# Decoder layer: Toeplitz mixing, self and cross attention, routed experts, feed-forward

A Trainium2 kernel in raw Bass, and a series of changes to it. Each change is traced through the code, then its result is given.

Each pass of `Fori(0, PAIRS)` handles two batch rows, and `schedule()` interleaves one `stream(j)` per row, the second running 14 steps behind the first. Every engine block walks the same `steps` list and emits its own share: TensorE fills the PSUM buffers `psA`, `psB`, `psO` and `psM`, VectorE and ScalarE drain them, `pool` splits values into bf16 pieces and computes reciprocal roots, and `sp` issues DMAs. `number` adds up, from `marks`, `units` and `misc_names`, how many increments each semaphore should have had after each step. `value(pair, name, n)` turns such a count into a threshold: `pair * total[name]`, plus any amount in `PRIME`, plus `n`. Inside the loop the engines are ordered through such thresholds, so the counted increments must equal the issued ones.

## The inputs

The reference program's inputs, by name, type and shape:

~~~text
x: float32 [8, 256, 128]
ctx_1024: float32 [8, 64, 128]
L0_attn_A_log: float32 [128, 16]
L0_attn_W_B: float32 [16, 128]
L0_attn_W_C: float32 [128, 16]
L0_attn_D_skip: float32 [128]
L0_attn_log_dt: float32 [128]
L0_attn_W_in: float32 [256, 128]
L0_attn_b_in: float32 [256]
L0_attn_W_out: float32 [128, 128]
L0_attn_b_out: float32 [128]
L0_attn_ln_g: float32 [128]
L0_attn_ln_b: float32 [128]
L0_xattn_w_q: float32 [128, 128]
L0_xattn_w_k: float32 [128, 128]
L0_xattn_w_v: float32 [128, 128]
L0_xattn_w_o: float32 [128, 128]
L0_xattn_b_q: float32 [128]
L0_xattn_b_k: float32 [128]
L0_xattn_b_v: float32 [128]
L0_xattn_b_o: float32 [128]
L0_ffn_q_w: float32 [128, 128]
L0_ffn_q_b: float32 [128]
L0_ffn_k_w: float32 [128, 64]
L0_ffn_k_b: float32 [64]
L0_ffn_v_w: float32 [128, 64]
L0_ffn_v_b: float32 [64]
L0_ffn_o_w: float32 [128, 128]
L0_ffn_o_b: float32 [128]
L0_ffn_router_w: float32 [128, 8]
L0_ffn_router_b: float32 [8]
L0_ffn_w1: float32 [8, 128, 256]
L0_ffn_b1: float32 [8, 256]
L0_ffn_w2: float32 [8, 256, 128]
L0_ffn_b2: float32 [8, 128]
L1_attn_w_q: float32 [128, 128]
L1_attn_w_k: float32 [128, 32]
L1_attn_w_v: float32 [128, 32]
L1_attn_w_o: float32 [128, 128]
L1_attn_g: float32 [128]
L1_xattn_Wq: float32 [128, 128]
L1_xattn_bq: float32 [128]
L1_xattn_Wk: float32 [32, 128]
L1_xattn_bk: float32 [32]
L1_xattn_Wv: float32 [32, 128]
L1_xattn_bv: float32 [32]
L1_xattn_Wo: float32 [128, 128]
L1_xattn_bo: float32 [128]
L1_ffn_w1: float32 [128, 512]
L1_ffn_b1: float32 [512]
L1_ffn_w2: float32 [512, 128]
L1_ffn_b2: float32 [128]
~~~

## The kernel

This version passes the check below. Parts that the changes do not touch are left out, as marked.

~~~python
from contextlib import ExitStack
import numpy as np
import concourse.bass as bass
import concourse.mybir as mybir
F32 = mybir.dt.float32
BF16 = mybir.dt.bfloat16
ALU = mybir.AluOpType
ACT = mybir.ActivationFunctionType
AX = mybir.AxisListType
B, S, D, C = 8, 256, 128, 64
T = S // 128
PAIRS = B // 2
H = 16
NS = 16
E = 8
MS = 2
DEN = 8
LN_EPS = 1e-5
RMS_EPS = float(np.finfo(np.float32).eps)
LAYERS = {
    "x0": dict(d=8, W=64, HB=2, KG=8, scale=8.0 ** -0.5, cross=True),
    "s0": dict(d=4, W=32, HB=4, KG=4, scale=0.5, cross=False),
# ... lines 23 to 25 left out
Q_PARTS = ((0, 1, 3), (3, 2, 2), (4, 1, 1))
K_PARTS = ((2, 1, 3), (0, 5, 2), (1, 1, 1))
A_BANKS, B_BANKS, P_SLOTS = 2, 2, 8
W_COLS = [("win", 256), ("wb", 16), ("wout", 128),
# ... lines 30 to 36 left out
R_COLS = [("bout", 128), ("x0bq", 256), ("x0bk", 128), ("x0bv", 128), ("x0bo", 128),
# ... lines 38 to 40 left out
T_COLS = [("rf", 16), ("qcos", 16), ("qsin", 16), ("kcos", 8), ("ksin", 8)]
def columns(table):
    at, out = 0, {}
    for name, width in table:
        out[name] = (at, at + width)
        at += width
    return out, at
W_AT, W_N = columns(W_COLS)
R_AT, R_N = columns(R_COLS)
T_AT, T_N = columns(T_COLS)
class Step:
    def __init__(self, kind, L=None, j=0, q=0):
        self.kind, self.L, self.j, self.q = kind, L, j, q
def stream(j):
    out = [Step(k, "m", j) for k in ("T1", "T2", "T3", "T4", "T5", "T6")]
    def attention(L):
        out.extend([Step("P1", L, j), Step("P2", L, j), Step("P3", L, j)])
        out.extend(Step("A", L, j, q) for q in range(4))
        out.append(Step("N", L, j))
        out.extend(Step(k, L, j, q) for k, q in
                   (("S", 0), ("S", 1), ("V", 0), ("S", 2), ("V", 1), ("S", 3), ("V", 2), ("V", 3)))
        out.extend([Step("F1", L, j), Step("F2", L, j), Step("F3", L, j)])
# ... lines 63 to 70 left out
    out.append(Step("H", "s0", j, E - 1))
    attention("s1")
    attention("x1")
    out.extend([Step("P1", "f", j), Step("G", "f", j, 0), Step("G", "f", j, 1), Step("H", "f", j, 0)])
    return out
LEAD = 14
def schedule():
    first, second = stream(0), stream(1)
    out = [Step("C", "x0"), Step("C", "x1")] + first[:LEAD]
    for n in range(len(second)):
        out.append(second[n])
        if n + LEAD < len(first):
            out.append(first[n + LEAD])
    return out
def misc_names(s):
    L = LAYERS.get(s.L, {})
# ... lines 87 to 92 left out
    if s.kind == "C":
        return ["kv", "kT"]
    if s.kind == "R2":
        return ["cT", "cb"]
    if s.kind in ("T1", "T2", "T3", "T4", "T5", "T6", "P1", "P2", "F1", "F2", "F3", "R1"):
        return ["m"]
    return []
def units(s):
    cross = s.L in LAYERS and LAYERS[s.L]["cross"]
    if s.kind == "A":
        return (1 if cross else 4), 0
    if s.kind == "S":
        return 0, (1 if cross else 4)
    if s.kind == "G":
        return 0, 1
    if s.kind == "H":
        return 1, 0
    return 0, 0
def marks(s):
    out = {}
    cross = s.L in LAYERS and LAYERS[s.L]["cross"]
    if s.kind in ("T1", "P1"):
        twice = 2 if s.kind == "T1" or s.L == "s1" else 1
        out.update(stats_ready=twice, rstd_ready=twice, xn_ready=1)
    if s.kind == "P2" and s.L == "x1":
        out["qk_ready"] = 1
    if s.kind == "C" and s.L == "x1":
        out["qk_ready"] = 1
    if s.kind in ("P3", "C"):
        out["split_done"] = 1
    if s.kind == "P3" and not cross:
        out["qblk_loaded"] = 64
    if s.kind == "N":
        out["max_in_slots"] = 1
        if not cross:
            out["mrow_loaded"] = 64
    if s.kind == "T5":
        out["y_ready"] = 1
    if s.kind in ("T6", "F3", "R2") or (s.kind == "H" and s.L == "f"):
        if not (s.kind == "F3" and s.L == "s0"):
            out["base_ready"] = 1
    if s.kind == "F1":
        out[f"ot_drained{s.j}"] = 1
    if s.kind == "V":
        out["p_used"] = 1 if cross else 4
    if s.kind == "R1":
        out.update(logits_ready=1, router_exp=1, gates_ready=1)
    if s.kind == "H" and s.L == "f":
        out["stored"] = 16
    return out
def number(steps):
    k = a = b = 0
    total, per_bank, where_p = {}, [0, 0], []
    for s in steps:
        s.misc = {}
        for name in misc_names(s):
            bank = k % 2
            per_bank[bank] += 1
            s.misc[name] = (bank, per_bank[bank])
            k += 1
        na, nb = units(s)
        s.a, s.b = a, b
        a += na
        b += nb
        for name, n in marks(s).items():
            total[name] = total.get(name, 0) + n
        s.after = dict(total)
    for s in steps:
        if s.kind == "S":
            v = next(x for x in steps if (x.kind, x.L, x.j, x.q) == ("V", s.L, s.j, s.q))
            where_p += [(s.b + n, "p_used", v.after["p_used"]) for n in range(units(s)[1])]
        if s.kind == "G":
            h = next(x for x in steps if (x.kind, x.L, x.j, x.q) == ("H", s.L, s.j, s.q if s.L == "s0" else 0))
            where_p.append((s.b, "a_filled", h.a + 1))
    total.update(a_filled=a, a_drained=a, b_filled=b, b_drained=b)
    for m in range(2):
        total[f"misc_filled{m}"] = total[f"misc_drained{m}"] = per_bank[m]
    return total, {unit: (name, n) for unit, name, n in where_p}
DVE_STEPS, POOL_STEPS, ACT_STEPS = 179, 72, 0
def decoder(nc, x_in, ctx_in, w_in, w1_in, w2_in, b2_in, fw1_in, fw2_in, wc_in, rows_in, rope_in, flip_in, out):
    steps = schedule()
    total, p_release = number(steps)
    total.update(dve_step=DVE_STEPS, pool_step=POOL_STEPS, act_step=ACT_STEPS, x_loaded0=16, x_loaded1=16, ctx_loaded=48)
    PRIME = dict(a_drained=A_BANKS, b_drained=B_BANKS, p_used=16, a_filled=16)
    with ExitStack() as ctx:
        def sb(name, shape, dt=F32):
            return ctx.enter_context(nc.sbuf_tensor(name, shape, dt))
        def both(name, shape, dt=F32):
            return [sb(f"{name}{j}", shape, dt) for j in range(2)]
        def sem(name):
            return ctx.enter_context(nc.semaphore(name))
        W = sb("W", [128, W_N])
        w1 = sb("w1", [128, E * 2 * 128])
        w2 = sb("w2", [128, E * 2 * D])
        fw1 = sb("fw1", [128, 512])
        fw2 = sb("fw2", [128, 4 * D])
        b2 = sb("b2", [128, D])
        wc = sb("wc", [128, D])
        rows = sb("rows", [128, R_N])
        rope = sb("rope", [128, T_N])
        identb = sb("identb", [128, 128], BF16)
        minus_half = sb("minus_half", [128, T])
        zero = sb("zero", [128, 1])
        wait_carrier = sb("wait_carrier", [128, 1])
        ln_eps = sb("ln_eps", [128, T])
        rms_eps = sb("rms_eps", [128, T])
        dt = sb("dt", [128, 8])
        toep = sb("toep", [128, NS, S])
        x = both("x", [128, T, D])
        base = both("base", [128, T, D])
        xn = both("xn", [128, T, D])
        xn2 = both("xn2", [128, T, D])
        xnT = both("xnT", [128, S])
        stats = both("stats", [128, T, 6])
        mv = both("mv", [128, T, 2])
        ms = both("ms", [128, T])
        veps = both("veps", [128, T])
        rstd = both("rstd", [128, T])
        xpT = both("xpT", [128, S])
        zs = both("zs", [128, S])
        bdiag = [sb("bdiag", [128, T, NS * 32 + 32])] * 2
        xm = both("xm", [128, S])
        y1 = both("y1", [128, S])
        y2 = both("y2", [128, S])
        qf = both("qf", [128, T, 128])
        qt1 = [y1[j][:, :].rearrange("p (t c) -> p t c", t=T) for j in range(2)]
        qt2 = [y2[j][:, :].rearrange("p (t c) -> p t c", t=T) for j in range(2)]
        kf = both("kf", [128, T, 64])
        qres = [sb("qres", [128, 256])] * 2
        qs = {32: both("qs32_", [128, T * H, 32], BF16), 64: both("qs64_", [128, T * H, 64], BF16)}
        ks = {"s0": both("ks_s0", [128, T * H, 32], BF16), "s1": both("ks_s1", [128, T * 4, 64], BF16)}
        QT = both("QT", [128, 8, S], BF16)
        QM = QT
        KT = both("KT", [128, 4, S], BF16)
        qblk = {"s0": both("qblk_s0", [128, H, S], BF16), "s1": both("qblk_s1", [128, H, S], BF16)}
        vp = {"s0": both("vp_s0", [128, T * H * 32 + 160]), "s1": both("vp_s1", [128, T * 8 * 32 + 160])}
        nmax = both("nmax", [128, T, H])
        ots = both("ots", [128, 2, S])
# ... lines 231 to 245 left out
        yout = both("yout", [128, T, D])
        ctxk = sb("ctxk", [128, 2, C])
        ctxp = sb("ctxp", [128, 2, 2, C])
        ckf = sb("ckf", [128, 128])
        ck1 = sb("ck1", [128, 32])
        ck2 = sb("ck2", [128, 32])
        ck3 = sb("ck3", [128, 32])
        cres = sb("cres", [128, 128])
        kx = {"x0": sb("kx0", [128, 16, 64], BF16), "x1": sb("kx1", [128, 8, 64], BF16)}
        kblk = {"x0": both("kblk0", [128, 8, 128], BF16), "x1": both("kblk1", [128, 4, 128], BF16)}
        vx = {"x0": both("vx0", [128, 8, 32]), "x1": both("vx1", [128, 8, 32])}
        P = sb("P", [128, P_SLOTS, 2, S])
        psA = ctx.enter_context(nc.psum_tensor("psA", [128, A_BANKS, 512], F32))
        psB = ctx.enter_context(nc.psum_tensor("psB", [128, B_BANKS, 512], F32))
        psO = ctx.enter_context(nc.psum_tensor("psO", [128, 2, 2, S], F32))
        psM = ctx.enter_context(nc.psum_tensor("psM", [128, 2, 512], F32))
        decay = nc.dram_tensor("decay_rows", [NS, 128 + S], F32, kind="Internal").ap()
        names = ["a_filled", "a_drained", "b_filled", "b_drained", "p_used",
                 "stats_ready", "rstd_ready", "xn_ready", "qk_ready", "split_done", "qblk_loaded",
                 "mrow_loaded", "max_in_slots", "y_ready", "base_ready",
                 "logits_ready", "router_exp", "gates_ready", "stored", "ctx_loaded", "dve_step", "pool_step", "act_step"]
        sems = {n: sem(n) for n in names}
        (a_filled, a_drained, b_filled, b_drained, p_used, stats_ready, rstd_ready, xn_ready, qk_ready,
         split_done, qblk_loaded, mrow_loaded, max_in_slots, y_ready, base_ready,
         logits_ready, router_exp, gates_ready, stored, ctx_loaded,
         dve_step, pool_step, act_step) = (sems[n] for n in names)
        misc_filled = [sem(f"misc_filled{m}") for m in range(2)]
        misc_drained = [sem(f"misc_drained{m}") for m in range(2)]
        x_loaded = [sem(f"x_loaded{j}") for j in range(2)]
        ot_drained = [sem(f"ot_drained{j}") for j in range(2)]
        weights_loaded = sem("weights_loaded")
        weights2_loaded = sem("weights2_loaded")
        presets_done = sem("presets_done")
        eps_set = sem("eps_set")
        ident_ready = sem("ident_ready")
        dt_clipped = sem("dt_clipped")
        rates_ready = sem("rates_ready")
        logs_ready = sem("logs_ready")
        decay_terms = sem("decay_terms")
        decay_mean = sem("decay_mean")
        decay_row = sem("decay_row")
        decay_stored = sem("decay_stored")
        toep_loaded = sem("toep_loaded")
        flip_loaded = sem("flip_loaded")
        toep_flipped = sem("toep_flipped")
        toep_ready = sem("toep_ready")
        dt_sum = sem("dt_sum")
        dt_mean = sem("dt_mean")
        def value(pair, name, n):
            assert PRIME.get(name, 0) + n >= 0, name
            return pair * total[name] + (PRIME.get(name, 0) + n)
        def wc_(name):
            a, b = W_AT[name]
            return W[:, a:b]
        def row(name):
            a, b = R_AT[name]
            return rows[:, a:b]
        def tab(name):
            a, b = T_AT[name]
            return rope[:, a:b]
        def parts(tile, d, which):
            first, step, n = which
            v = tile[:, :, MS:MS + 6 * d].rearrange("p h (s d) -> p h s d", d=d)
            return v[:, :, first:first + (n - 1) * step + 1:step, :]
        def value_view(tile, G, half, lo, hi):
            v = tile[:, half * 144:half * 144 + G * 256].rearrange("p (g c e) -> p g c e", c=8, e=32)
            return v[:, :, 0:4, lo:hi]
        def bf(m):
            return psM[:, m, :].bitcast(BF16)
        presets = [0]
        block = ctx.enter_context(nc.Block())
        @block.sync
        def _(sp):
            sp.dma_start(W[:, :], w_in).then_inc(weights_loaded, 16)
            sp.dma_start(rows[:, :], rows_in.partition_broadcast(128)).then_inc(weights_loaded, 16)
            sp.dma_start(rope[:, :], rope_in).then_inc(weights_loaded, 16)
            sp.dma_start(wc[:, :], wc_in).then_inc(weights_loaded, 16)
            sp.dma_start(y2[0][:, 0:128], flip_in).then_inc(flip_loaded, 16)
            sp.wait_ge(presets_done, 1)
            sp.dma_start(decay[:, 0:128], y1[0][0:NS, 0:128]).then_inc(decay_stored, 16)
            sp.wait_ge(decay_row, NS // 2)
            sp.dma_start(decay[:, 128:128 + S].unsqueeze(0), P[0:1, :, :, :].rearrange("p a b s -> p (a b) s")).then_inc(decay_stored, 16)
            sp.wait_ge(decay_stored, 32)
            sp.dma_start(toep[:, :, :], bass.AP(decay.tensor, 1, [[1, 128], [128 + S, NS], [1, S]])).then_inc(toep_loaded, 16)
            with sp.Fori(0, PAIRS) as pair:
                sp.wait_ge(a_drained, value(pair, "a_drained", 0))
                for j in range(2):
                    sp.dma_start(x[j][:, :, :], x_in[pair * 2 + j].rearrange("(t p) d -> p t d", p=128)).then_inc(x_loaded[j], 16)
                sp.dma_start(ctxk[:, :, :], ctx_in[:, pair, :, :]).then_inc(ctx_loaded, 16)
                for a in range(2):
                    sp.dma_start(ctxp[:, :, a, :], ctx_in[:, pair, :, :]).then_inc(ctx_loaded, 16)
                for s in steps:
                    L = LAYERS.get(s.L)
                    if s.kind in ("P3", "N") and not L["cross"]:
                        HB, wd = L["HB"], L["W"]
                        halves = H // HB // 4
                        view = qblk[s.L][s.j][:, :, :].rearrange("p (g a) s -> p g a s", a=HB)
                        for n in range(halves):
                            m, c = s.misc[f"q{n}"]
                            sp.wait_ge(misc_drained[m], value(pair, f"misc_drained{m}", c))
                            for a in range(HB):
                                lo = wd * a
                                if s.kind == "P3":
                                    sp.dma_start(view[lo:lo + wd, 4 * n:4 * n + 4, a, :],
                                                 QT[s.j][lo:lo + wd, 4 * n:4 * n + 4, :]).then_inc(qblk_loaded, 16)
                                else:
                                    sp.dma_start(view[lo:lo + MS, 4 * n:4 * n + 4, a, :],
                                                 QM[s.j][lo:lo + MS, 4 * n:4 * n + 4, :]).then_inc(mrow_loaded, 16)
                    if s.kind == "H" and s.L == "f":
                        sp.wait_ge(a_drained, value(pair, "a_drained", s.a + 1))
                        sp.dma_start(out[pair * 2 + s.j].rearrange("(t p) d -> p t d", p=128), yout[s.j][:, :, :]).then_inc(stored, 16)
            sp.wait_ge(stored, total["stored"] * PAIRS)
        @block.gpsimd
        def _(pool):
            pool.memset(minus_half[:, :], -0.5).then_inc(eps_set, 1)
            pool.memset(ln_eps[:, :], LN_EPS).then_inc(eps_set, 1)
            pool.memset(rms_eps[:, :], RMS_EPS).then_inc(eps_set, 1)
            pool.memset(zero[:, :], 0.0).then_inc(eps_set, 1)
            pool.wait_ge(eps_set, 4)
            def preset(ap, v):
                presets[0] += 1
                pool.memset(ap, v).then_inc(presets_done, 1)
            preset(y1[0][:, :], 0.0)
            for j in range(2):
                for t in (qs[32][j], qs[64][j], ks["s0"][j], ks["s1"][j], qblk["s0"][j], qblk["s1"][j],
                          kblk["x0"][j], kblk["x1"][j], vx["x0"][j], vx["x1"][j], on4[j], gate[j]):
                    preset(t[:, :, :], 0.0)
                for t in (vp["s0"][j], vp["s1"][j]):
                    preset(t[:, :], 0.0)
            for t in (bdiag[0], kx["x0"], kx["x1"]):
                preset(t[:, :, :], 0.0)
            pool.wait_ge(presets_done, presets[0])
            for j in range(2):
                for t in (ks["s0"][j], ks["s1"][j]):
                    preset(t[:, :, 0:MS], 1.0)
                for half in range(2):
                    preset(value_view(vp["s0"][j], 4, half, DEN, DEN + 1), 1.0)
                    preset(value_view(vp["s1"][j], 2, half, DEN, DEN + 1), 1.0)
            for t in (kx["x0"], kx["x1"]):
                preset(t[:, :, 0:MS], 1.0)
            for half in range(2):
                pool.wait_ge(presets_done, presets[0])
                for j in range(2):
                    for name in ("x0", "x1"):
                        lo = 16 * half + DEN
                        preset(vx[name][j][64 * half:64 * half + 64, :, lo:lo + 1], 1.0)
            pool.wait_ge(presets_done, presets[0])
            pool.memset(dt[:, 4:5], 0.0).then_inc(a_drained, PRIME["a_drained"])
            pool.memset(dt[:, 5:6], 0.0).then_inc(b_drained, PRIME["b_drained"])
            pool.memset(dt[:, 6:7], 0.0).then_inc(p_used, PRIME["p_used"])
            pool.memset(dt[:, 7:8], 0.0).then_inc(a_filled, PRIME["a_filled"])
            with pool.Fori(0, PAIRS) as pair:
                done = [0]
                def mark(ins):
                    done[0] += 1
                    ins.then_inc(pool_step, 1)
                def settle():
                    pool.wait_ge(pool_step, value(pair, "pool_step", done[0]))
                def split(src, tile, d, which, rest, blank=None):
                    n = src.shape[1]
                    p1, p2, p3 = (parts(tile, d, w) for w in which)
                    a = src.unsqueeze(2)
                    nought = zero[:, :].unsqueeze(2).unsqueeze(3).broadcast_to([128, n, 3, d])
                    mark(pool.tensor_tensor(p1, a.broadcast_to([128, n, 3, d]), nought, ALU.subtract))
                    if blank is not None:
                        mark(pool.memset(blank, 0.0))
                    settle()
                    mark(pool.tensor_tensor(rest, src, p1[:, :, 0, :], ALU.subtract))
                    mark(pool.tensor_tensor(p2, a.broadcast_to([128, n, 2, d]), p1[:, :, 0:2, :], ALU.subtract))
                    settle()
                    return pool.tensor_tensor(p3[:, :, 0, :], rest, p2[:, :, 0, :], ALU.subtract)
                def rsqrt(s, j, k, src, eps):
                    n = s.after["stats_ready"] - marks(s)["stats_ready"] + k
                    pool.wait_ge(stats_ready, value(pair, "stats_ready", n))
                    mark(pool.tensor_tensor(veps[j][:, :], src, eps[:, :], ALU.add))
                    settle()
                    pool.tensor_tensor(rstd[j][:, :], veps[j][:, :], minus_half[:, :], ALU.pow).then_inc(rstd_ready, 1)
                for s in steps:
                    j = s.j
                    d = LAYERS[s.L]["d"] if s.L in LAYERS else 0
                    if s.kind in ("T1", "P1"):
                        rsqrt(s, j, 1, mv[j][:, :, 1], ln_eps)
                        if s.kind == "T1":
                            rsqrt(s, j, 2, mv[j][:, :, 1], ln_eps)
                        if s.L == "s1":
                            rsqrt(s, j, 2, ms[j][:, :], rms_eps)
                    if s.kind == "C":
# ... lines 433 to 441 left out
                    if s.kind == "P3":
                        p2 = next(y for y in steps if (y.kind, y.L, y.j) == ("P2", s.L, j))
                        if s.L in ("x1",):
                            pool.wait_ge(qk_ready, value(pair, "qk_ready", p2.after["qk_ready"]))
# ... lines 446 to 478 left out
        def _(act):
# ... lines 480 to 484 left out
            act.wait_ge(weights_loaded, 64)
            act.activation(dt[:, 0:1], wc_("logdt"), ACT.Exp).then_inc(decay_terms, 1)
            act.activation(xm[0][:, 0:NS], wc_("alog"), ACT.Exp).then_inc(decay_terms, 1)
            act.wait_ge(logs_ready, 1)
            for s_ in range(NS):
                act.activation(toep[:, s_, :], row("iota"), ACT.Exp, scale=xm[1][:, s_:s_ + 1]).then_inc(decay_terms, 1)
            with act.Fori(0, PAIRS) as pair:
                def free(s, name):
                    m, c = s.misc[name]
                    act.wait_ge(misc_filled[m], value(pair, f"misc_filled{m}", c))
                    return m
                def claim(unit):
                    last = unit - P_SLOTS
                    back = 0
                    if last < 0:
                        last = max(k for k in range(total["b_filled"]) if k % P_SLOTS == unit % P_SLOTS)
                        back = 1
                    name, n = p_release[last]
                    act.wait_ge(sems[name], value(pair, name, n - back * total[name]))
                    act.wait_ge(b_filled, value(pair, "b_filled", unit + 1))
                    return unit % P_SLOTS
                for s in steps:
# ... lines 507 to 522 left out
                    if s.kind == "P3" and not LAYERS[s.L]["cross"]:
                        m = free(s, "k")
                        KG = LAYERS[s.L]["KG"]
                        act.copy(KT[j][:, 0:KG, :], bf(m)[:, 0:KG * S]).then_inc(misc_drained[m], 1)
                    if s.kind == "S":
                        for n in range(units(s)[1]):
                            p = claim(s.b + n)
                            act.activation(P[:, p, :, :].rearrange("p a s -> p (a s)"), psB[:, (s.b + n) % B_BANKS, :], ACT.Exp,
                                           scale=LAYERS[s.L]["scale"]).then_inc(b_drained, 1)
                    if s.kind == "G":
                        p = claim(s.b)
                        bias = wc_("b1") if s.L == "s0" else wc_("fb1")
                        for f in range(2):
                            n = 2 * s.q + f
                            ins = act.activation(P[:, p, f, :], psB[:, s.b % B_BANKS, f * S:f * S + S], ACT.Gelu, bias=bias[:, n:n + 1])
                        ins.then_inc(b_drained, 1)
                    if s.kind == "F1":
                        v = next(y for y in steps if (y.kind, y.L, y.j, y.q) == ("V", s.L, j, 3))
                        act.wait_ge(p_used, value(pair, "p_used", v.after["p_used"]))
                        act.copy(ots[j][:, :, :].rearrange("p u s -> p (u s)"), psO[:, j, :, :].rearrange("p u s -> p (u s)")).then_inc(ot_drained[j], 1)
                    if s.kind == "F2":
                        m = free(s, "m")
# ... lines 545 to 555 left out
        def _(dve):
            dve.wait_ge(weights_loaded, 64)
            dve.tensor_copy(identb[:, :], wc_("ident")).then_inc(ident_ready, 1)
            dve.wait_ge(decay_terms, 2)
            dve.tensor_scalar(dt[:, 1:2], dt[:, 0:1], 1e-4, 1.0, ALU.max, ALU.min).then_inc(dt_clipped, 1)
            dve.wait_ge(dt_clipped, 1)
            dve.tensor_scalar(xm[1][:, 0:NS], xm[0][:, 0:NS], dt[:, 1:2], -1.0, ALU.mult, ALU.mult).then_inc(rates_ready, 1)
            dve.wait_ge(rates_ready, 1)
            dve.tensor_scalar(xm[1][:, 0:NS], xm[1][:, 0:NS], float(np.log(1e-8)), float(np.log1p(-1e-8)), ALU.max, ALU.min).then_inc(logs_ready, 1)
            dve.wait_ge(dt_sum, 1)
            dve.tensor_copy(dt[:, 2:3], psM[:, 0, 0:1]).then_inc(dt_mean, 1)
            for n in range(NS // 2):
                dve.wait_ge(decay_mean, n + 1)
# ... lines 569 to 573 left out
            with dve.Fori(0, PAIRS) as pair:
                done = [0]
                def mark(ins):
                    done[0] += 1
                    ins.then_inc(dve_step, 1)
                def settle():
                    dve.wait_ge(dve_step, value(pair, "dve_step", done[0]))
                def filled(s, name="m"):
                    m, c = s.misc[name]
                    dve.wait_ge(misc_filled[m], value(pair, f"misc_filled{m}", c))
                    return m
                def drained(s, name="m"):
                    m, c = s.misc[name]
                    dve.wait_ge(misc_drained[m], value(pair, f"misc_drained{m}", c))
# ... lines 588 to 617 left out
                for s in steps:
                    j = s.j
                    L = LAYERS.get(s.L)
                    d = L["d"] if L else 0
                    if s.kind in ("T1", "P1"):
                        if s.kind == "T1":
                            dve.wait_ge(x_loaded[j], value(pair, f"x_loaded{j}", 16))
                        elif prev[j].kind == "H":
                            dve.wait_ge(a_drained, value(pair, "a_drained", prev[j].a + 1))
                        else:
                            drained(prev[j], "cb" if prev[j].kind == "R2" else "m")
# ... lines 629 to 635 left out
                    if s.kind == "T3":
# ... lines 637 to 639 left out
                        dve.tensor_scalar(bdiag[j][:, :, 0:NS * 33:33], psM[:, m, 0:T * NS].rearrange("p (t s) -> p t s", t=T),
                                          dt[:, 2:3], None, ALU.mult).then_inc(misc_drained[m], 1)
                    if s.kind == "T5":
                        m = filled(s)
# ... lines 644 to 734 left out
                    if s.kind in ("P3", "N"):
                        if s.kind == "N":
                            q = qs[L["W"]][j]
                            nm = nmax[j][:, :, :].rearrange("p t h -> p (t h)")
                            last_a = [y for y in steps if (y.kind, y.L, y.j) == ("A", s.L, j)][-1]
                            dve.wait_ge(a_drained, value(pair, "a_drained", last_a.a + units(last_a)[0]))
                            mark(dve.tensor_copy(q[:, :, 0], nm))
                            settle()
# ... lines 743 to 747 left out
                    if s.kind == "A":
                        for n in range(units(s)[0]):
                            dve.wait_ge(a_filled, value(pair, "a_filled", s.a + n + 1))
                            ps = psA[:, (s.a + n) % A_BANKS, :]
                            if L["cross"]:
                                dve.tensor_reduce(nmax[j][:, :, 4 * s.q:4 * s.q + 4],
                                                  ps.rearrange("p (t h c) -> p t h c", t=T, c=C), AX.X, ALU.max,
                                                  negate=True).then_inc(a_drained, 1)
                            else:
                                h = 4 * s.q + n
                                dve.tensor_reduce(nmax[j][:, :, h], ps.rearrange("p (t c) -> p t c", t=T), AX.X, ALU.max,
                                                  negate=True).then_inc(a_drained, 1)
                    if s.kind == "F1":
                        m = filled(s)
# ... lines 762 to 825 left out
                    if s.kind == "H":
                        dve.wait_ge(a_filled, value(pair, "a_filled", s.a + 1))
                        ps = psA[:, s.a % A_BANKS, :]
                        if s.L == "s0":
                            if prev[j].kind == "R2":
                                drained(prev[j], "cb")
                            else:
                                dve.wait_ge(a_drained, value(pair, "a_drained", prev[j].a + 1))
                            for t in range(T):
                                ins = dve.scalar_tensor_tensor(x[j][:, t, :], ps[:, t * D:t * D + D], gate[j][:, t, s.q:s.q + 1],
                                                               x[j][:, t, :], ALU.mult, ALU.add)
                                if t == 0:
                                    mark(ins)
                            ins.then_inc(a_drained, 1)
                            prev[j] = s
                        else:
                            dve.wait_ge(base_ready, value(pair, "base_ready", s.after["base_ready"]))
                            dve.wait_ge(stored, value(pair, "stored", 0))
                            dve.tensor_tensor(yout[j][:, :, :].rearrange("p t d -> p (t d)"), ps[:, 0:S],
                                              base[j][:, :, :].rearrange("p t d -> p (t d)"), ALU.add).then_inc(a_drained, 1)
                print("dve steps", done[0]) if done[0] != DVE_STEPS else None
        @block.tensor
        def _(pe):
            pe.wait_ge(weights_loaded, 64)
            pe.wait_ge(ident_ready, 1)
            pe.wait_ge(dt_clipped, 1)
            pe.matmul(psM[:, 0, 0:1], wc_("ones"), dt[:, 1:2], start=True, stop=True).then_inc(dt_sum, 1)
            for n in range(NS // 2):
                pe.wait_ge(decay_terms, 2 + 2 * n + 2)
# ... lines 855 to 870 left out
            with pe.Fori(0, PAIRS) as pair:
                def take(s, name="m"):
                    m, c = s.misc[name]
                    pe.wait_ge(misc_drained[m], value(pair, f"misc_drained{m}", c - 1))
                    return m
                def drained(s, name="m"):
                    m, c = s.misc[name]
                    pe.wait_ge(misc_drained[m], value(pair, f"misc_drained{m}", c))
                def reuse(name, unit, banks):
                    last = unit - banks
                    if last < 0:
                        last = max(k for k in range(total[name]) if k % banks == unit % banks) - total[name]
                    pe.wait_ge(sems[name], value(pair, name, last + 1))
                def to_columns(m, src):
                    for t in range(T):
                        ins = pe.transpose(psM[:, m, t * 128:t * 128 + 128], src[:, t, :], wc_("ident"))
                    return ins
                def find(kind, s, q=None):
                    return next(y for y in steps if (y.kind, y.L, y.j) == (kind, s.L, s.j) and (q is None or y.q == q))
                for s in steps:
                    j = s.j
                    L = LAYERS.get(s.L)
# ... lines 893 to 961 left out
                    if s.kind in ("P3", "N"):
# ... lines 963 to 966 left out
                        HB, KG = L["HB"], L["KG"]
# ... lines 968 to 984 left out
                    if s.kind == "A":
# ... lines 986 to 993 left out
                        for n in range(units(s)[0]):
# ... lines 995 to 1003 left out
                            else:
                                h = 4 * s.q + n
                                kg = (h // L["HB"]) % L["KG"]
                                for t in range(T):
                                    ins = pe.matmul(ps[:, t * S:t * S + S], qblk[s.L][j][:, h, t * 128:t * 128 + 128],
                                                    KT[j][:, kg, :], start=True, stop=True)
                            ins.then_inc(a_filled, 1)
                    if s.kind == "S":
                        if s.q == 0:
# ... lines 1013 to 1032 left out
                    if s.kind == "V":
                        sc = find("S", s, s.q)
                        nu = units(sc)[1]
                        pe.wait_ge(b_drained, value(pair, "b_drained", sc.b + nu))
                        if s.q == 0:
                            name = f"ot_drained{j}"
                            pe.wait_ge(ot_drained[j], value(pair, name, find("F1", s).after[name] - 1))
                        if L["cross"]:
                            for i in range(2):
# ... lines 1042 to 1045 left out
                        else:
                            u, half = s.q // 2, s.q % 2
                            nh = 16 if s.L == "s0" else 8
                            for kc in range(2):
                                for c in range(4):
                                    h = 4 * s.q + c
                                    lo = (kc * nh + h % nh) * 32
                                    ins = pe.matmul(psO[32 * c:32 * c + 32, j, u, :], vp[s.L][j][:, lo:lo + 32],
                                                    P[:, (sc.b + 2 * (c // 2) + kc) % P_SLOTS, c % 2, :],
                                                    start=(half == 0 and kc == 0), stop=(half == 1 and kc == 1), skip_group_check=True)
                        ins.then_inc(p_used, nu)
                    if s.kind == "F1":
                        name = f"ot_drained{j}"
                        pe.wait_ge(ot_drained[j], value(pair, name, s.after[name]))
                        m = take(s)
                        for n in range(4):
# ... lines 1062 to 1101 left out
                    if s.kind == "H":
                        gs = [find("G", s, s.q)] if s.L == "s0" else [find("G", s, 0), find("G", s, 1)]
                        w = w2 if s.L == "s0" else fw2
                        pe.wait_ge(b_drained, value(pair, "b_drained", gs[-1].b + 1))
                        reuse("a_drained", s.a, A_BANKS)
                        last = 2 * len(gs) - 1
                        for t in range(T):
                            for n in range(last + 1):
                                g = gs[n // 2]
                                k = 2 * s.q + n
                                ins = pe.matmul(psA[:, s.a % A_BANKS, t * D:t * D + D], P[:, g.b % P_SLOTS, n % 2, t * 128:t * 128 + 128],
                                                w[:, k * D:k * D + D], start=(n == 0), stop=(n == last))
                        ins.then_inc(a_filled, 1)
def kernel(**inputs):
    from concourse import bacc
# ... lines 1117 to 1119 left out
    def pack(table, parts):
        assert [n for n, _ in table] == list(parts), [n for n, _ in table]
        out = [np.asarray(parts[n], f32).reshape(-1, w) for n, w in table]
        return np.ascontiguousarray(np.concatenate(out, axis=1))
# ... lines 1124 to 1178 left out
    aps = [nc.dram_tensor(n, a.shape, mybir.dt.from_np(a.dtype), kind="ExternalInput").ap() for n, a in arrays.items()]
    out = nc.dram_tensor("y", (B, S, D), F32, kind="ExternalOutput").ap()
# ... lines 1181 to 1184 left out
~~~

## The check

Each version is built for the chip and then run in the instruction-level simulator with its race detector on. The run must end, and the outputs must be finite and agree with the reference within bounds. A version can fail by a data race (a PSUM bank conflict among them), a semaphore race, a deadlock, NaN or inf, wrong values, a read of memory that it has not written, or a refusal by the build. The simulator fills memory that was never written with NaN and refuses most reads of bytes that still belong to an earlier tile.

## Change 1, to the kernel above

~~~diff
--- before.py
+++ after.py
@@ -114,7 +114,7 @@
     if s.kind in ("T1", "P1"):
         twice = 2 if s.kind == "T1" or s.L == "s1" else 1
         out.update(stats_ready=twice, rstd_ready=twice, xn_ready=1)
-    if s.kind == "P2" and s.L == "x1":
+    if s.kind == "P2" and s.L in ("s1", "x1"):
         out["qk_ready"] = 1
     if s.kind == "C" and s.L == "x1":
         out["qk_ready"] = 1
~~~

The change makes `marks` count one `qk_ready` increment for the P2 step of layer "s1" as well as "x1", which raises `total["qk_ready"]` and later `after` counts. Two things are to be checked: whether each pair of `Fori` issues exactly as many `qk_ready` increments as `marks` counts, and whether the P3 wait of `pool` on `p2.after["qk_ready"]` is met by the "x1" P2 it names.

In the printed lines `marks` feeds only `number` and a threshold in `rsqrt`, and the diff adds no instruction that increments `qk_ready`. In the printed kernel `total["qk_ready"]` is 3: one for C "x1" and one for each "x1" P2. That kernel is given as passing. Fewer than 3 issued per pair would starve its last `pool` wait, and an uncounted one from "s1" would let `pool` read before the "x1" P2 had written. So 3 are issued, while the edit counts 5.

"s1" lies 19 steps ahead of "x1" in `stream`, and the second stream trails by `LEAD = 14`. Both "s1" P2 steps are therefore numbered before the first "x1" P2, whose `p2.after["qk_ready"]` becomes 1 + 2 + 1 = 4. In pair 0, C and that P2 supply 2; the other "x1" P2 can only make 3.

`pool` stops there, before its split. A fourth increment belongs to the next pair, whose inputs `sp` loads only after `sp.wait_ge(a_drained, value(pair, "a_drained", 0))` has counted this layer's scores, which need the halted split. All four pairs would supply 12 against a last threshold of 3 * 5 + 5 = 20.

Verdict: it deadlocks.

Result: the version deadlocked.

~~~text
DeadlockException: Deadlock detected!
simulate(): machine quiescent with 9 timeline(s) still parked — deadlock:
  Core 0: DVE waits for PE, PE waits for PL, PL waits for DVE.
  The program has branches, so an instruction said to be still to come may never run.
  Core 0: DVE is stuck at I-2477 (TensorCopy, kernel.py:747): misc_filled1 (Sem124) is 37 and must be >= 38. PE I-2738 (Matmult, kernel.py:944) adds 1 on each pass of its loop, and PE is stuck in that loop at I-4358; 47 more instructions would add to it.
  Core 0: PE is stuck at I-4358 (EventSemaphore, just before kernel.py:982): split_done (Sem109) is 8 and must be >= 9. PL I-259 (TensorTensor, kernel.py:416) adds 1 on each pass of its loop, and PL is stuck in that loop at I-526; 9 more instructions would add to it.
[cut]
~~~

## Change 2, to the kernel above

~~~diff
--- before.py
+++ after.py
@@ -173,7 +173,8 @@
     steps = schedule()
     total, p_release = number(steps)
     total.update(dve_step=DVE_STEPS, pool_step=POOL_STEPS, act_step=ACT_STEPS, x_loaded0=16, x_loaded1=16, ctx_loaded=48)
-    PRIME = dict(a_drained=A_BANKS, b_drained=B_BANKS, p_used=16, a_filled=16)
+    PRIME = dict(a_drained=A_BANKS, b_drained=B_BANKS, p_used=16, a_filled=16, misc_drained0=1, misc_drained1=1,
+                 ot_drained0=1, ot_drained1=1, stored=16)
     with ExitStack() as ctx:
         def sb(name, shape, dt=F32):
             return ctx.enter_context(nc.sbuf_tensor(name, shape, dt))
@@ -197,6 +198,7 @@
         ln_eps = sb("ln_eps", [128, T])
         rms_eps = sb("rms_eps", [128, T])
         dt = sb("dt", [128, 8])
+        tokens = sb("tokens", [128, 9])
         toep = sb("toep", [128, NS, S])
         x = both("x", [128, T, D])
         base = both("base", [128, T, D])
@@ -292,7 +294,7 @@
         dt_sum = sem("dt_sum")
         dt_mean = sem("dt_mean")
         def value(pair, name, n):
-            assert PRIME.get(name, 0) + n >= 0, name
+            assert PRIME.get(name, 0) + n > 0, name
             return pair * total[name] + (PRIME.get(name, 0) + n)
         def wc_(name):
             a, b = W_AT[name]
@@ -354,7 +356,7 @@
                     if s.kind == "H" and s.L == "f":
                         sp.wait_ge(a_drained, value(pair, "a_drained", s.a + 1))
                         sp.dma_start(out[pair * 2 + s.j].rearrange("(t p) d -> p t d", p=128), yout[s.j][:, :, :]).then_inc(stored, 16)
-            sp.wait_ge(stored, total["stored"] * PAIRS)
+            sp.wait_ge(stored, total["stored"] * PAIRS + PRIME["stored"])
         @block.gpsimd
         def _(pool):
             pool.memset(minus_half[:, :], -0.5).then_inc(eps_set, 1)
@@ -390,10 +392,9 @@
                         lo = 16 * half + DEN
                         preset(vx[name][j][64 * half:64 * half + 64, :, lo:lo + 1], 1.0)
             pool.wait_ge(presets_done, presets[0])
-            pool.memset(dt[:, 4:5], 0.0).then_inc(a_drained, PRIME["a_drained"])
-            pool.memset(dt[:, 5:6], 0.0).then_inc(b_drained, PRIME["b_drained"])
-            pool.memset(dt[:, 6:7], 0.0).then_inc(p_used, PRIME["p_used"])
-            pool.memset(dt[:, 7:8], 0.0).then_inc(a_filled, PRIME["a_filled"])
+            for n, s in enumerate((a_drained, b_drained, p_used, a_filled, misc_drained[0], misc_drained[1],
+                                   ot_drained[0], ot_drained[1], stored)):
+                pool.memset(tokens[:, n:n + 1], 0.0).then_inc(s, tuple(PRIME.values())[n])
             with pool.Fori(0, PAIRS) as pair:
                 done = [0]
                 def mark(ins):
~~~

The change primes `misc_drained`, `ot_drained` and `stored` as well, moves the priming memsets to a new `tokens` buffer, requires positive thresholds in `value`, and raises the final `stored` wait. Two things are to be checked: whether the order of `PRIME.values()` pairs each semaphore with its own amount, and whether every wait on a newly primed semaphore includes that amount and so still orders what it guards.

`PRIME` now holds, in insertion order, `a_drained` 2, `b_drained` 2, `p_used` 16, `a_filled` 16, `misc_drained0` 1, `misc_drained1` 1, `ot_drained0` 1, `ot_drained1` 1 and `stored` 16. The `enumerate` tuple names the same nine semaphores in that order, and `tokens` has nine columns, so each gets its own amount. Ahead of these memsets `pool` waits only on `eps_set` and `presets_done`, which it increments itself, so the tokens always arrive.

The printed waits on the new names, the final one apart, go through `value`: `take`, both `drained` helpers, the V and F1 waits, the P3 and N waits of `sp`, and the H wait on `stored`. A first `take` asks for 1, met by the token; the next on that bank asks for 2, token plus one drain. H asks for 32 per earlier pair plus 16, and the final wait for 128 + 16.

The strict assertion also holds. `reuse` reaches -1 + 2 = 1 at its lowest. `claim` reaches -3 + 16 = 13 on `p_used` and -1 + 16 = 15 on `a_filled`.

Verdict: it passes the check.

Result: the version passed the check.

## Change 3, to the kernel above

~~~diff
--- before.py
+++ after.py
@@ -114,7 +114,7 @@
     if s.kind in ("T1", "P1"):
         twice = 2 if s.kind == "T1" or s.L == "s1" else 1
         out.update(stats_ready=twice, rstd_ready=twice, xn_ready=1)
-    if s.kind == "P2" and s.L == "x1":
+    if s.kind == "P2" and s.L in ("s1", "x1"):
         out["qk_ready"] = 1
     if s.kind == "C" and s.L == "x1":
         out["qk_ready"] = 1
@@ -173,7 +173,8 @@
     steps = schedule()
     total, p_release = number(steps)
     total.update(dve_step=DVE_STEPS, pool_step=POOL_STEPS, act_step=ACT_STEPS, x_loaded0=16, x_loaded1=16, ctx_loaded=48)
-    PRIME = dict(a_drained=A_BANKS, b_drained=B_BANKS, p_used=16, a_filled=16)
+    PRIME = dict(a_drained=A_BANKS, b_drained=B_BANKS, p_used=16, a_filled=16, misc_drained0=1, misc_drained1=1,
+                 ot_drained0=1, ot_drained1=1, stored=16)
     with ExitStack() as ctx:
         def sb(name, shape, dt=F32):
             return ctx.enter_context(nc.sbuf_tensor(name, shape, dt))
@@ -292,7 +293,7 @@
         dt_sum = sem("dt_sum")
         dt_mean = sem("dt_mean")
         def value(pair, name, n):
-            assert PRIME.get(name, 0) + n >= 0, name
+            assert PRIME.get(name, 0) + n > 0, name
             return pair * total[name] + (PRIME.get(name, 0) + n)
         def wc_(name):
             a, b = W_AT[name]
~~~

The change counts a `qk_ready` increment for the "s1" P2 step, adds `misc_drained`, `ot_drained` and `stored` amounts to `PRIME`, and makes `value` require positive thresholds. Two things are to be checked: whether every amount in `PRIME` is matched by an increment of that semaphore before the first wait needing it, and whether the `qk_ready` increments issued per pair equal `total["qk_ready"]`.

The `gpsimd` block still has four priming memsets, for `a_drained`, `b_drained`, `p_used` and `a_filled`. `PRIME` nevertheless lists five more names, so `value` adds 1 to every `misc_drained` and `ot_drained` threshold and 16 to `stored`. `number` starts at `k = 0`, which gives the first C step's "kv" bank 0 with count 1. For it, `take` waits on `misc_drained[0]` for `value(0, "misc_drained0", 0)` = 1.

That semaphore stands at 0. It rises when a reader drains the bank, as T3 does with `then_inc(misc_drained[m], 1)`, and a reader first passes `filled` on VectorE or `free` on ScalarE, either of which needs `misc_filled[0]` at 1 or more. Bank 0 of `psM` is filled by TensorE, which is held at `take`. The first fill waits for a drain, and the first drain waits for that fill.

The `qk_ready` count is a second fault: 1 + 2 + 2 = 5 counted per pair, with no increment added for the "s1" steps. Its printed wait is in P3 of "x1", while C opens the list from `schedule`, so the bank 0 wait is reached first and TensorE does not pass it.

Verdict: it deadlocks.

Result: the version deadlocked.

~~~text
DeadlockException: Deadlock detected!
simulate(): machine quiescent with 31 timeline(s) still parked — deadlock:
  core 0 I-1454: parked on SemWait { wait: SyncWait { sync_type: semaphore, id: 123, ant_name: Some("misc_filled0"), wait_mode: sem_ge_reg, wait_value: None, wait_reg: Some("DVE_tmp_1451") }, receive_overhead_ns: 7 }
  core 0 I-1455: parked on DeviceAcquire { device: Engine { engine: DVE, component: WAIT_STAGE }, role: OTHER, parts: DeviceParts { mask: 65535, mode: 0 } }
  core 0 I-1456: parked on DeviceAcquire { device: Engine { engine: DVE, component: WAIT_STAGE }, role: OTHER, parts: DeviceParts { mask: 65535, mode: 0 } }
  core 0 I-1457: parked on DeviceAcquire { device: Engine { engine: DVE, component: WAIT_STAGE }, role: OTHER, parts: DeviceParts { mask: 65535, mode: 0 } }
[cut]
~~~
